# A change to a kernel

A Trainium2 kernel in raw Bass. Each change is traced through the code before it is run; then its result is given, and at the end why.

## The inputs

From the reference program:

~~~python
kernel_name = 'mk_adaln_d1_jaxref_r4_9c84b6'
~~~

The reference program's inputs, by name, type and shape:

~~~text
L0_attn_X: float32 [4, 512, 512]
L0_attn_W_in: float32 [1536, 512]
L0_attn_b_in: float32 [1536]
L0_attn_W_out: float32 [512, 512]
L0_attn_b_out: float32 [512]
L0_ffn_gate_w: float32 [64, 512]
L0_ffn_gu_w: float32 [64, 256, 512]
L0_ffn_dp_w: float32 [64, 512, 128]
L0_ffn_sh_gate_w: float32 [128, 512]
L0_ffn_sh_up_w: float32 [128, 512]
L0_ffn_sh_down_w: float32 [512, 128]
L0_ffn_sh_gate1_w: float32 [1, 512]
L0_c: float32 [4, 512]
L0_wmod: float32 [512, 3072]
~~~

## The kernel

This version passes the check below. Parts that the changes do not touch are left out, as marked.

~~~python
from contextlib import ExitStack
import numpy as np
import concourse.bass as bass
from concourse import mybir
ALU = mybir.AluOpType
ACT = mybir.ActivationFunctionType
F32 = mybir.dt.float32
BF16 = mybir.dt.bfloat16
I32 = mybir.dt.int32
U32 = mybir.dt.uint32
P = 128
BATCH = 4
SEQ = 512
D = 512
KC = D // P
TPB = SEQ // P
TOKENS = BATCH * SEQ
TILES = TOKENS // P
ROT = D // 2
HALF = ROT // 2
EXPERTS = 64
TOPK = 8
INNER = 128
EV = EXPERTS + 1
GU = 2 * INNER
WROW = KC * GU + D
WSLOTS = 4
SLOT_COLS = TOKENS // P
PAD_ID = TOKENS
ROWS = TOKENS + P
EXPERT_TILES = TOKENS * TOPK // P + EXPERTS
PLAN = EXPERT_TILES + 8
ROUND = 8
AHEAD = 5
YBUFS = 4
ROUNDS = EXPERT_TILES // ROUND
assert AHEAD <= ROUND == PLAN - EXPERT_TILES
DUMMY_COL = EV * SLOT_COLS
NMOD = 6
LN_EPS = 1e-5
NEG = -3.0e38
C_ID, C_TRI, C_TRI65, C_IOTA, C_FLAT = 0, 128, 256, 256 + EV, 256 + EV + EXPERTS
C_TOK = C_FLAT + PLAN
CONSTS = C_TOK + TILES
class Tally:
    def __init__(self, sem, start=0):
        self.sem, self.start, self.n = sem, start, 0
    def mark(self, ins):
        ins.then_inc(self.sem, 1)
        self.n += 1
        return self.start + self.n
def build(nc, x_in, w_in, b_col, b_row, w_out, b_out, gates, experts, c_t, w_mod, tables, rope_rows,
          rope_cols, out):
    slots = nc.dram_tensor("slot_table", [P * EXPERTS * SLOT_COLS, 2], I32)
    h2_rows = nc.dram_tensor("h2_rows", [ROWS, D], F32)
    acc = [nc.dram_tensor(f"ffn_sum{i}", [ROWS, D], F32) for i in range(2)]
    mod_rows = nc.dram_tensor("mod_rows", [BATCH, NMOD * D], F32)
    ctx = ExitStack()
    with ctx:
        def sb(name, shape, dt=F32):
            return ctx.enter_context(nc.sbuf_tensor(name, shape, dt))
        def sem(name):
            return ctx.enter_context(nc.semaphore(name))
# ... lines 64 to 86 left out
        xn = sb("xn", [P, TPB, D])
        h2 = sb("h2", [P, TPB, D])
        h2T = sb("h2T", [P, KC, SEQ])
        rows_a = sb("rows_a", [P, 3, D])
        rows_b = sb("rows_b", [P, 2, D])
        rows_g = sb("rows_g", [P, BATCH, D])
        gate_w = sb("gate_w", [P, KC, EV])
# ... lines 94 to 154 left out
        rounds_i = sb("rounds_i", [1, 1], I32)
        xg = [a[:, i, :] for a in (xn, h2) for i in range(TPB)]
        ids = [sb(f"ids{i}", [P, 2], I32) for i in range(ROUND)]
        xT = [h2T[:, i, :].rearrange("p (k t) -> p k t", k=KC) for i in range(4)]
# ... lines 159 to 162 left out
        sum_b = [front[:, TILES * D:].rearrange("p (g d) -> p g d", g=b_front)[:, g, :] if g < b_front else
                 wqkv[:, (g - b_front) * D:(g - b_front + 1) * D] for g in range(TILES)]
        modr = [h2[0:BATCH, 0:3, :], h2T[0:BATCH, 0:3, :]]
        bout_r = h2[0:BATCH, 3, :]
        first = [h2T[0:BATCH, 3, :], shared_inter[0:BATCH, :]]
        mod_t = [shared_w[0:BATCH, i * D:(i + 1) * D] for i in range(3)]
        bank = [ctx.enter_context(nc.psum_tensor(f"bank{i}", [P, 512], F32)) for i in range(8)]
# ... lines 170 to 180 left out
        s_rows_a = sem("s_rows_a")
        s_rows_b = sem("s_rows_b")
        s_rows_g = sem("s_rows_g")
        s_zero = sem("s_zero")
# ... lines 185 to 207 left out
        s_pres = sem("s_pres")
        s_res = sem("s_res")
        s_tpA = sem("s_tpA")
        s_hT = sem("s_hT")
# ... lines 212 to 220 left out
        s_as = sem("s_as")
        s_woa = sem("s_woa")
        s_o = sem("s_o")
        s_or = sem("s_or")
        s_mv2 = sem("s_mv2")
        s_xn2 = sem("s_xn2")
        s_h2m = sem("s_h2m")
        s_shw = sem("s_shw")
        s_shg = sem("s_shg")
# ... lines 230 to 233 left out
        s_shx = sem("s_shx")
        s_h2 = sem("s_h2")
        s_tpC = sem("s_tpC")
        s_h2T = sem("s_h2T")
        s_g = sem("s_g")
# ... lines 239 to 251 left out
        s_plan = sem("s_plan")
        s_w = sem("s_w")
        s_xg = [sem(f"s_xg{i}") for i in range(ROUND)]
        s_ids = sem("s_ids")
        s_T = sem("s_T")
        s_xT = sem("s_xT")
        s_G = sem("s_G")
        s_sl = sem("s_sl")
        s_in = sem("s_in")
        s_I = sem("s_I")
        s_iT = sem("s_iT")
        s_d = sem("s_d")
        s_y = sem("s_y")
        s_sc = [sem("s_sc0"), sem("s_sc1")]
        s_fl = [sem(f"s_fl{i}") for i in range(TILES // 2)]
        s_fs = sem("s_fs")
        s_fm = sem("s_fm")
        s_fo = sem("s_fo")
        s_out = sem("s_out")
        x_view = x_in.rearrange("(b i p) d -> b p i d", i=TPB, p=P)
        out_view = out.rearrange("(g p) d -> p g d", p=P)
        x_tiles = x[:, :].rearrange("p (g d) -> p g d", g=TILES)
        h2_view = h2_rows[0:TOKENS, :].rearrange("(b i p) d -> b p i d", i=TPB, p=P)
        acc_view = [a[0:TOKENS, :].rearrange("(g p) d -> p g d", p=P) for a in acc]
        ex_view = experts
        def x_at(g):
            return x[:, bass.ds(g * D, D)]
        def mod_row(m, b):
            return mod_rows[b, m * D:(m + 1) * D].unsqueeze(0).to_broadcast([P, D])
        def apart(eng):
            eng.nop(nofuse=True)
        def rounds_used(eng):
            return eng.value_load(rounds_i[0:1, 0:1], min_val=0, max_val=ROUNDS - 1) + 1
        block = ctx.enter_context(nc.Block())
        @block.sync
        def _(sp):
            sp.dma_start(cT[:, :], c_t).then_inc(s_small, 16)
            sp.dma_start(bqc[:, :], b_col).then_inc(s_small, 16)
            sp.dma_start(bout_r, b_out.to_broadcast([BATCH, D])).then_inc(s_small, 16)
            def load_wmod(m):
                sp.dma_start(wmod[m], w_mod[:, :, m * D:(m + 1) * D]).then_inc(s_wmod[m], 16)
            load_wmod(0)
            load_wmod(1)
            sp.dma_start(x_tiles[:, 0:TPB, :], x_view[0]).then_inc(s_x0, 16)
            sp.dma_start(const[:, :], tables).then_inc(s_const, 16)
            load_wmod(2)
            sp.dma_start(win[:, :, D:3 * D], w_in[:, :, D:3 * D]).then_inc(s_win[1], 16)
            sp.dma_start(bias_kv[:, :, :], b_row.unsqueeze(0).to_broadcast([P, 2, D])).then_inc(s_att, 16)
            sp.dma_start(kcos[:, :, :], rope_rows[0]).then_inc(s_att, 16)
            sp.dma_start(ksin[:, :, :], rope_rows[1]).then_inc(s_att, 16)
            sp.dma_start(win[:, :, 0:D], w_in[:, :, 0:D]).then_inc(s_win[0], 16)
            sp.dma_start(qcos[:, :], rope_cols[0]).then_inc(s_late, 16)
            sp.dma_start(qsin[:, :], rope_cols[1]).then_inc(s_late, 16)
            sp.dma_start(wo[:, :, :], w_out).then_inc(s_late, 16)
            sp.dma_start(gate_w[:, :, :], gates).then_inc(s_late, 16)
            def load_rows_a(b):
                for m in range(3):
                    sp.dma_start(rows_a[:, m, :], mod_row(m, b)).then_inc(s_rows_a, 16)
            def load_rows_b(b):
                for m in range(2):
                    sp.dma_start(rows_b[:, m, :], mod_row(3 + m, b)).then_inc(s_rows_b, 16)
            def store_rows(half):
                sp.wait_ge(s_modr, half + 1)
                sp.dma_start(mod_rows[:, :].rearrange("b (m d) -> b m d", m=NMOD)[:, 3 * half:3 * half + 3, :],
                             modr[half]).then_inc(s_modw, 16)
                sp.wait_ge(s_modw, 16 * (half + 1))
            store_rows(0)
            load_rows_a(0)
            sp.dma_start(x_tiles[:, TPB:2 * TPB, :], x_view[1]).then_inc(s_x1, 16)
            for m in range(3, NMOD):
                load_wmod(m)
            for b in range(2, BATCH):
                sp.dma_start(x_tiles[:, b * TPB:(b + 1) * TPB, :], x_view[b]).then_inc(s_xrest, 16)
            store_rows(1)
            load_rows_b(0)
            for b in range(BATCH):
                sp.dma_start(rows_g[:, b, :], mod_row(5, b)).then_inc(s_rows_g, 16)
            sp.dma_start(shared_w[:, :], experts[0]).then_inc(s_shw, 16)
            sp.wait_ge(s_fill, 2)
            sp.dma_start(slots[:, :].rearrange("(p c) w -> p c w", p=P), tbl[:, 0:EXPERTS * SLOT_COLS, :]).then_inc(s_prefill, 16)
            sp.dma_start(h2_rows[TOKENS:ROWS, :], zrow[:, :]).then_inc(s_zero, 16)
            for a in acc:
                sp.dma_start(a[:, :].rearrange("(g p) d -> p g d", p=P),
                             zrow[:, :].unsqueeze(1).to_broadcast([P, ROWS // P, D])).then_inc(s_zero, 16)
            for b in range(BATCH):
                if b + 1 < BATCH:
                    sp.wait_ge(s_woa, KC * (b + 1))
                    sp.wait_ge(s_res, TPB * (b + 1))
                    load_rows_a(b + 1)
                sp.wait_ge(s_h2, TPB * (b + 1))
                sp.dma_start(h2_view[b], h2[:, :, :]).then_inc(s_h2w, 16)
                if b + 1 < BATCH:
                    load_rows_b(b + 1)
            def load_w(e):
                slot = (e & (WSLOTS - 1)) * WROW
                sp.dma_start(wqkv[:, bass.ds(slot, WROW)], ex_view[bass.ds(e, 1)].rearrange("o p w -> (o p) w")).then_inc(s_w, 16)
            for e in range(1, WSLOTS + 1):
                if e > 1:
                    sp.wait_ge(s_w, 16 * (e - 1))
                load_w(e)
            for done in s_scat:
                sp.wait_ge(done, 16 * TOPK * TILES // 2)
            for i in range(4):
                n = EXPERTS * SLOT_COLS // 4
                sp.dma_start(tbl[:, SLOT_COLS + i * n:SLOT_COLS + (i + 1) * n, :],
                             slots[:, :].rearrange("(p c) w -> p c w", p=P)[:, i * n:(i + 1) * n, :]).then_inc(s_tbl[i], 16)
            sp.wait_ge(s_plan, 2)
            with sp.Fori(WSLOTS + 1, EV) as e:
                done = sp.value_load(cum_i[0:1, bass.ds(e - WSLOTS, 1)], min_val=1, max_val=EXPERT_TILES)
                sp.wait_ge(s_d, done)
                apart(sp)
                sp.wait_ge(s_w, 16 * e - 16)
                apart(sp)
                load_w(e)
            sp.wait_ge(s_w, 16 * EXPERTS)
            used = rounds_used(sp)
            for added in s_sc:
                sp.wait_ge(added, used * (16 * ROUND // 2))
            apart(sp)
            for g in range(0, TILES, 2):
# ... lines 372 to 380 left out
        def _(pool):
            pool.memset(tbl[:, :, :], 0).then_inc(s_pres, 1)
            pool.memset(zrow[:, :], 0.0).then_inc(s_fill, 1)
            pool.wait_ge(s_pres, 1)
            pool.iota(tbl[:, :, 0], pattern=[[0, DUMMY_COL + 1]], base=PAD_ID, channel_multiplier=1).then_inc(s_fill, 1)
            PRES = 2 * TPB
            def residual(b):
                t = Tally(s_pres, PRES * b + 1)
                for i in range(TPB):
                    g = x_at(b * TPB + i)
                    pool.wait_ge(s_rows_a, 48 * (b + 1))
                    pool.wait_ge(s_xn, TPB * b + i + 1)
                    if i:
                        pool.wait_ge(s_res, TPB * b + i)
                    elif not (isinstance(b, int) and b == 0):
                        pool.wait_ge(s_res, TPB * b)
                    apart(pool)
                    a = t.mark(pool.tensor_tensor(pool_t, xn[:, i, :], rows_a[:, 1, :], ALU.mult))
                    c = t.mark(pool.tensor_tensor(g, g, rows_a[:, 2, :], ALU.add))
                    pool.wait_ge(s_pres, c)
                    apart(pool)
                    pool.tensor_tensor(g, g, pool_t, ALU.add).then_inc(s_res, 1)
            def scatter(b):
                for i in range(TPB):
                    pool.wait_ge(s_place, 2 * (b + 1 + (i if b == BATCH - 1 else 0)))
                    for k in range(TOPK):
                        pool.indirect_dma_start(
                            out=slots[:, :], out_offset=bass.IndirectOffsetOnAxis(ap=place[b % 2][:, i, k:k + 1], axis=0),
                            in_=pay[b % 2][:, i, k, :], in_offset=None).then_inc(s_scat[b % 2], 16)
            residual(0)
            residual(1)
            residual(2)
            pool.wait_ge(s_prefill, 16)
            scatter(0)
            residual(3)
            for b in range(1, BATCH):
                scatter(b)
            pool.wait_ge(s_tbl[0], 16)
            pool.wait_ge(s_plan, 2)
            pool.wait_ge(s_h2w, 16 * BATCH)
            pool.wait_ge(s_tpC, KC * BATCH)
            pool.wait_ge(s_zero, 48)
            def added(r, s, back):
                return 16 * (ROUND // 2) * r + 16 * (s // 2 - back // 2 + 1)
            def gather(t, r, s):
                col = pool.value_load(plan[0:1, 0, bass.ds(t, 1)], min_val=0, max_val=DUMMY_COL)
                if not (isinstance(t, int) and t < ROUND):
                    pool.wait_ge(s_sc[s % 2], added(r, s, ROUND))
                pool.tensor_copy(ids[s][:, :], tbl[:, bass.ds(col, 1), :].rearrange("p o w -> p (o w)")).then_inc(s_ids, 1)
                pool.wait_ge(s_ids, t + 1)
                if not (isinstance(t, int) and t < ROUND):
                    pool.wait_ge(s_T, t - ROUND + 1)
                apart(pool)
                pool.indirect_dma_start(
                    out=xg[s], out_offset=None, in_=h2_rows[:, :],
                    in_offset=bass.IndirectOffsetOnAxis(ap=ids[s][:, 0:1], axis=0)).then_inc(s_xg[s], 16)
            def add_rows(t, r, s):
                pool.wait_ge(s_y, t + 1)
                if not (isinstance(t, int) and t < 2):
                    pool.wait_ge(s_sc[s % 2], added(r, s, 2))
                apart(pool)
                pool.indirect_dma_start(
                    out=acc[s % 2][:, :], out_offset=bass.IndirectOffsetOnAxis(ap=ids[s][:, 0:1], axis=0),
                    in_=yb[s % YBUFS], in_offset=None, compute_op=ALU.add).then_inc(s_sc[s % 2], 16)
            for n in range(AHEAD):
                gather(n, 0, n)
            for i in range(1, 4):
                pool.wait_ge(s_tbl[i], 16)
            def round_pool(r):
                for s in range(ROUND):
                    n = s + AHEAD
                    gather(r * ROUND + n, r + n // ROUND, n % ROUND)
                    add_rows(r * ROUND + s, r, s)
# ... lines 454 to 460 left out
            for g in range(TILES):
                pool.wait_ge(s_fl[g // 2], 32)
                pool.tensor_tensor(sum_a[:, g, :], sum_a[:, g, :], sum_b[g], ALU.add).then_inc(s_fs, 1)
        @block.scalar
        def _(sc):
            sc.wait_ge(s_small, 48)
            sc.activation(silu_c[:, :], cT[:, :], ACT.Silu).then_inc(s_silu, 1)
            def take_root(b, n):
                sc.wait_ge(s_var[n], b + 1)
                sc.activation(root[:, n, :], var[:, n, :], ACT.Sqrt).then_inc(s_root[n], 1)
            def norm1(b):
                take_root(b, 0)
                sc.wait_ge(s_mv, b + 1)
                if not (isinstance(b, int) and b == 0):
                    sc.wait_ge(s_tpA, KC * b)
                    sc.wait_ge(s_res, TPB * b)
                for i in range(TPB):
                    sc.activation(xn[:, i, :], x_at(b * TPB + i), ACT.Identity, bias=shift[:, i:i + 1],
                                  scale=rstd[:, i:i + 1]).then_inc(s_xn, 1)
            def turned_h(b):
                sc.wait_ge(s_modv, 1)
                if b:
                    sc.wait_ge(s_q, KC * b)
                for c in range(KC):
                    sc.wait_ge(s_tpA, KC * b + c + 1)
                    at = c * BATCH + b
                    sc.activation(hT[:, c, :], bank[c % 2][:, :], ACT.Identity, bias=firstc[:, at:at + 1],
                                  scale=firstc[:, KC * BATCH + at:KC * BATCH + at + 1]).then_inc(s_hT, 1)
            def key_norms(b):
                for i in range(TPB):
                    sc.wait_ge(s_kro, TPB * b + i + 1)
                    if i == 0 and b:
                        sc.wait_ge(s_rn, b)
                    if i == 0 and b >= 3:
                        sc.wait_ge(s_shi, b - 2)
                    if i or b:
                        sc.wait_ge(s_ksq, TPB * b + i)
                    sc.activation(square_junk, kb, ACT.Square, accum_out=ksq[:, i:i + 1]).then_inc(s_ksq, 1)
                take_root(b, 2)
            def take_q(b):
                if b:
                    sc.wait_ge(s_o, TPB * b)
                for c in range(KC):
                    sc.wait_ge(s_q, KC * b + c + 1)
                    sc.activation(qT[:, c, :], bank[4 + c % 2][:, :], ACT.Identity,
                                  bias=bqc[:, c:c + 1]).then_inc(s_qT, 1)
            def norm2(b):
                if b:
                    sc.wait_ge(s_h2w, 16 * b)
                take_root(b, 1)
                sc.wait_ge(s_mv2, b + 1)
                for i in range(TPB):
                    sc.activation(h2[:, i, :], x_at(b * TPB + i), ACT.Identity, bias=shift2[:, i:i + 1],
                                  scale=rstd2[:, i:i + 1]).then_inc(s_xn2, 1)
            def turned_h2(b):
                if b:
                    sc.wait_ge(s_shg, b)
                for c in range(KC):
                    sc.wait_ge(s_tpC, KC * b + c + 1)
                    at = c * BATCH + b
                    sc.activation(h2T[:, c, :], bank[c % 2][:, :], ACT.Identity, scale=secondc[:, at:at + 1],
                                  bias=secondc[:, KC * BATCH + at:KC * BATCH + at + 1]).then_inc(s_h2T, 1)
            def exponents(b):
                if b:
                    sc.wait_ge(s_place, 2 * b)
                sc.wait_ge(s_top, b + 1)
                for i in range(TPB):
                    sc.activation(etop[:, i, :], topv[:, i, :], ACT.Exp, bias=ntop[:, i:i + 1],
                                  accum_out=esum[:, i:i + 1]).then_inc(s_ex, 1)
                if b:
                    sc.wait_ge(s_gate, b)
                sc.activation(esh[:, :], logit[:, :, 0], ACT.Exp, scale=-1.0).then_inc(s_ex, 1)
            def shared_silu(b):
                sc.wait_ge(s_shg, b + 1)
                if b:
                    sc.wait_ge(s_shi, b)
                sc.wait_ge(s_ksq, TPB * min(b + 3, BATCH))
                sc.activation(shared_act[:, :], bank[2][:, :], ACT.Silu).then_inc(s_shs, 1)
            norm1(0)
            turned_h(0)
            key_norms(0)
            norm1(1)
            take_q(0)
            turned_h(1)
            key_norms(1)
            for b in range(BATCH):
                if b + 2 < BATCH:
                    norm1(b + 2)
                norm2(b)
                if b + 1 < BATCH:
                    take_q(b + 1)
                if b + 2 < BATCH:
                    turned_h(b + 2)
                    key_norms(b + 2)
                turned_h2(b)
                exponents(b)
                shared_silu(b)
            def take_x(t, s):
                sc.wait_ge(s_T, t + 1)
                if not (isinstance(t, int) and t < 4):
                    sc.wait_ge(s_G, t - 3)
                sc.activation(h2T[:, s % 4, :], bank[s % 2][:, :], ACT.Copy).then_inc(s_xT, 1)
            def silu(t, s):
                sc.wait_ge(s_G, t + 1)
                if not (isinstance(t, int) and t < 2):
                    sc.wait_ge(s_in, t - 1)
                sc.activation(act[s % 2], bank[2 + s % 2][:, 0:INNER], ACT.Silu).then_inc(s_sl, 1)
            def round_act(r):
                for s in range(ROUND):
                    take_x(r * ROUND + s + 1, s + 1)
                    silu(r * ROUND + s, s)
            take_x(0, 0)
            round_act(0)
            sc.wait_ge(s_plan, 2)
            used = rounds_used(sc)
            with sc.Fori(1, ROUNDS) as r:
                with sc.If(r < used):
                    round_act(r)
        @block.vector
        def _(ve):
            def step(t, ins):
                ve.wait_ge(t.sem, t.mark(ins))
            t0 = Tally(s_v)
            ve.memset(ones_bf[:, :], 1.0).then_inc(s_cst, 1)
            ve.memset(ones1[:, :], 1.0).then_inc(s_cst, 1)
            ve.memset(mask[:, :, 0:1], 1.0).then_inc(s_cst, 1)
            ve.memset(seen[:, TPB, :], 0.0).then_inc(s_cst, 1)
            ve.wait_ge(s_const, 16)
            ve.tensor_copy(tri_bf[:, :], const[:, C_TRI:C_TRI + P]).then_inc(s_cst, 1)
            def one_over_root(t, n, to):
                step(t, ve.reciprocal(to, root[:, n, :]))
                step(t, ve.tensor_tensor(corr[:, n, :], to, to, ALU.mult))
                step(t, ve.tensor_tensor(corr[:, n, :], corr[:, n, :], var[:, n, :], ALU.mult))
                step(t, ve.tensor_scalar(corr[:, n, :], corr[:, n, :], -0.5, 1.5, ALU.mult, ALU.add))
            def stats1(b):
                t = Tally(s_vl, (2 * TPB + 5) * b)
                if not (isinstance(b, int) and b == 0):
                    ve.wait_ge(s_xn, TPB * b)
                    ve.wait_ge(s_mv, b)
                for i in range(TPB):
                    a = t.mark(ve.bn_stats(stats[:, i, :], x_at(b * TPB + i)))
                for i in range(TPB):
                    ve.wait_ge(s_vl, a - TPB + 1 + i)
                    apart(ve)
                    c = t.mark(ve.bn_aggr(mean_var[:, i, :], stats[:, i, :]))
                ve.wait_ge(s_vl, c)
                ve.tensor_scalar(var[:, 0, :], mean_var[:, :, 1], LN_EPS, None, ALU.add).then_inc(s_var[0], 1)
                ve.wait_ge(s_root[0], b + 1)
                one_over_root(t, 0, rstd[:, :])
                step(t, ve.tensor_tensor(rstd[:, :], rstd[:, :], corr[:, 0, :], ALU.mult))
                ve.scalar_tensor_tensor(out=shift[:, :], in0=mean_var[:, :, 0], scalar=-1.0, in1=rstd[:, :],
                                        op0=ALU.mult, op1=ALU.mult).then_inc(s_mv, 1)
# ... lines 613 to 615 left out
            t0.mark(ve.tensor_copy(first[0], mod_bank[0]))
            step(t0, ve.tensor_scalar(first[1], mod_bank[1], 1.0, None, ALU.add))
            ve.nop().then_inc(s_first, 1)
            ve.wait_ge(s_modT, 1)
            ve.tensor_copy(firstc[:, :], bank[2][:, 0:2 * KC * BATCH]).then_inc(s_modv, 1)
            def away_from_zero(m, to):
                g = mod_bank[m]
                ve.wait_ge(s_mod, m + 1)
                t0.mark(ve.tensor_scalar(mod_t[0], g, 0.0, 2.0, ALU.is_ge, ALU.mult))
                step(t0, ve.tensor_scalar(mod_t[2], g, -1.0, 0.25, ALU.mult, ALU.max))
                step(t0, ve.tensor_tensor(mod_t[1], g, mod_t[2], ALU.max))
                step(t0, ve.tensor_scalar(mod_t[2], mod_t[0], -1.0, None, ALU.add))
                step(t0, ve.tensor_tensor(to, mod_t[2], mod_t[1], ALU.mult))
            away_from_zero(2, modr[0][:, 0, :])
            step(t0, ve.tensor_tensor(mod_t[0], bout_r, first[0], ALU.add))
            t0.mark(ve.tensor_tensor(modr[0][:, 1, :], modr[0][:, 0, :], first[1], ALU.mult))
            step(t0, ve.tensor_tensor(modr[0][:, 2, :], modr[0][:, 0, :], mod_t[0], ALU.mult))
            ve.nop().then_inc(s_modr, 1)
            VA = TPB * 6 + 4
            VQ = 4 + 1
            def keys_values(b):
                t = Tally(s_va, VA * b)
                for i in range(TPB):
                    ve.wait_ge(s_kv, 2 * TPB * b + 2 * i + 1)
                    if i or not (isinstance(b, int) and b == 0):
                        ve.wait_ge(s_ksq, TPB * b + i)
                        ve.wait_ge(s_kvp, TPB * b + i)
                    t.mark(ve.tensor_tensor(kb, bank[2][:, :], bias_kv[:, 0, :], ALU.add))
                    ve.wait_ge(s_va, t.start + t.n)
                    ve.nop().then_inc(s_kvr, 1)
# ... lines 646 to 648 left out
                    step(t, ve.tensor_tensor(kb[:, 0:ROT], kb[:, 0:ROT], kcos[:, i, :], ALU.mult))
                    step(t, ve.tensor_tensor(kb[:, 0:ROT], kb[:, 0:ROT], rope_t[:, 0:ROT], ALU.add))
                    ve.nop().then_inc(s_kro, 1)
                    ve.wait_ge(s_kv, 2 * TPB * b + 2 * i + 2)
                    step(t, ve.tensor_tensor(vb, bank[3][:, :], bias_kv[:, 1, :], ALU.add))
                    ve.nop().then_inc(s_kvr, 1)
                    if i == 0 and not (isinstance(b, int) and b == 0):
# ... lines 656 to 666 left out
            def rope_queries(b):
                t = Tally(s_vq, VQ * b)
                ve.wait_ge(s_qT, KC * b + 2)
                if not (isinstance(b, int) and b == 0):
                    ve.wait_ge(s_qro, 2 * b)
                t.mark(ve.tensor_tensor(rope_q[0], qT[:, 1, :], qsin[:, :], ALU.mult))
                c = t.mark(ve.tensor_tensor(rope_q[1], qT[:, 0, :], qsin[:, :], ALU.mult))
                ve.wait_ge(s_vq, c)
                t.mark(ve.tensor_tensor(qT[:, 0, :], qT[:, 0, :], qcos[:, :], ALU.mult))
                c = t.mark(ve.tensor_tensor(qT[:, 1, :], qT[:, 1, :], qcos[:, :], ALU.mult))
                ve.wait_ge(s_vq, c)
                ve.tensor_tensor(qT[:, 0, :], qT[:, 0, :], rope_q[0], ALU.subtract).then_inc(s_qro, 1)
                ve.tensor_tensor(qT[:, 1, :], qT[:, 1, :], rope_q[1], ALU.add).then_inc(s_qro, 1)
                assert t.n == VQ - 1, t.n
            def weigh_w_out(b):
                t = Tally(s_vq, VQ * b + VQ - 1)
                ve.wait_ge(s_as, b + 1)
                ve.wait_ge(s_rows_a, 48 * (b + 1))
                if not (isinstance(b, int) and b == 0):
                    ve.wait_ge(s_woa, KC * b)
                step(t, ve.tensor_copy(asum[:, :], bank[6][:, 0:KC]))
                if not (isinstance(b, int) and b == 0):
                    ve.wait_ge(s_o, TPB * b)
                for k in range(KC):
                    ve.scalar_tensor_tensor(out=woa[:, k, :], in0=wo[:, k, :], scalar=asum[:, k:k + 1],
                                            in1=rows_a[:, 0, :], op0=ALU.mult, op1=ALU.mult).then_inc(s_woa, 1)
            VD = 1 + TPB * TOPK + 6
            def read_ranks(b):
                t = Tally(s_vd, VD * b)
                if b >= 2:
                    ve.wait_ge(s_scat[b % 2], 16 * TOPK * TPB * (b // 2))
                ve.wait_ge(s_rk, TPB * (b + 1))
                step(t, ve.tensor_copy(rank_all[:, :, :].rearrange("p i e -> p (i e)"), bank[6][:, 8:8 + TPB * EV]))
                ve.nop().then_inc(s_rd, 1)
                return t
            def pick_ranks(t, i):
                for k in range(TOPK):
                    c = t.mark(ve.scalar_tensor_tensor(
                        out=pick[:, k, :], in0=const[:, C_IOTA:C_IOTA + EXPERTS], scalar=topif[:, i, k:k + 1],
                        in1=rank_all[:, i, 1:EV], op0=ALU.is_equal, op1=ALU.mult,
                        accum_out=rank_f[:, i, k:k + 1]))
                ve.wait_ge(s_vd, c)
            def make_pairs(t, b, i=None):
                at, n = (slice(None), TPB) if i is None else (slice(i, i + 1), 1)
                if i is None or i == 0:
                    t.mark(ve.reciprocal(rsum[:, :], esum[:, :]))
                step(t, ve.tensor_copy(rank_i[:, at, :], rank_f[:, at, :]))
                t.mark(ve.tensor_scalar(place_r[:, at, :], rank_i[:, at, :], P - 1, 10, ALU.bitwise_and, ALU.logical_shift_left))
                t.mark(ve.tensor_scalar(place_q[:, at, :], rank_i[:, at, :], 7, None, ALU.logical_shift_right))
                step(t, ve.tensor_scalar(place_e[:, at, :], idx_i[:, at, :], 4, None, ALU.logical_shift_left))
                step(t, ve.tensor_tensor(place_q[:, at, :], place_q[:, at, :], place_e[:, at, :], ALU.bitwise_or))
                ve.tensor_tensor(place[b % 2][:, at, :], place_q[:, at, :], place_r[:, at, :], ALU.bitwise_or).then_inc(s_place, 1)
                ids_at = C_TOK + b * TPB + (i or 0)
                t_ids = const[:, ids_at:ids_at + n].unsqueeze(2).to_broadcast([P, n, TOPK])
                ve.tensor_copy(pay[b % 2][:, at, :, 0], t_ids).then_inc(s_pay, 1)
                ve.wait_ge(s_pay, b + 1 + (i or 0))
                ve.tensor_tensor(pay[b % 2][:, at, :, 1].bitcast(F32), etop[:, at, :],
                                 rsum[:, at].unsqueeze(2).to_broadcast([P, n, TOPK]), ALU.mult).then_inc(s_place, 1)
                assert t.n == VD or i is not None, t.n
            VB = 3 * TPB + 5
            def add_x(b):
                t = Tally(s_vb, VB * b)
                early = b and b < BATCH - 1
                if early:
                    find = read_ranks(b - 1)
                    pick_ranks(find, 0)
                if b:
                    ve.wait_ge(s_mv2, b)
                    ve.wait_ge(s_xn2, TPB * b)
                for i in range(TPB):
                    g = x_at(b * TPB + i)
                    if early and i + 1 < TPB:
                        pick_ranks(find, i + 1)
                    elif early:
                        make_pairs(find, b - 1)
                    ve.wait_ge(s_o, TPB * b + i + 1)
                    ve.wait_ge(s_res, TPB * b + i + 1)
                    step(t, ve.tensor_tensor(g, bank[4 + i % 2][:, :], g, ALU.add))
                    ve.nop().then_inc(s_or, 1)
                    step(t, ve.bn_stats(stats2[:, i, :], g))
                    apart(ve)
                    step(t, ve.bn_aggr(mean_var2[:, i, :], stats2[:, i, :]))
                ve.tensor_scalar(var[:, 1, :], mean_var2[:, :, 1], LN_EPS, None, ALU.add).then_inc(s_var[1], 1)
                ve.wait_ge(s_root[1], b + 1)
                one_over_root(t, 1, rstd2[:, :])
                step(t, ve.tensor_tensor(rstd2[:, :], rstd2[:, :], corr[:, 1, :], ALU.mult))
                ve.scalar_tensor_tensor(out=shift2[:, :], in0=mean_var2[:, :, 0], scalar=-1.0,
                                        in1=rstd2[:, :], op0=ALU.mult, op1=ALU.mult).then_inc(s_mv2, 1)
                assert t.n == VB
            def finish_h2(b):
                ve.wait_ge(s_rows_b, 32 * (b + 1))
                ve.wait_ge(s_tpC, KC * (b + 1))
                for i in range(TPB):
                    ve.wait_ge(s_xn2, TPB * b + i + 1)
                    ve.tensor_tensor(h2[:, i, :], h2[:, i, :], rows_b[:, 0, :], ALU.mult).then_inc(s_h2m, 1)
                    ve.wait_ge(s_h2m, TPB * b + i + 1)
                    ve.tensor_tensor(h2[:, i, :], h2[:, i, :], rows_b[:, 1, :], ALU.add).then_inc(s_h2, 1)
            VC = 2 + 4 * TPB + 4
            def choose(b):
                t = Tally(s_vc, VC * b)
                if b:
                    ve.wait_ge(s_rk, TPB * b)
                    ve.wait_ge(s_ex, (TPB + 1) * b)
                step(t, ve.tensor_copy(seen[:, 0, :], seen[:, TPB, :]))
                ve.wait_ge(s_g, TPB * (b + 1))
                step(t, ve.tensor_copy(logit[:, :, :].rearrange("p i e -> p (i e)"), bank[7][:, 0:TPB * EV]))
                apart(ve)
                for i in range(TPB):
                    c = t.mark(ve.max(topv[:, i, :], logit[:, i, 1:EV]))
                ve.wait_ge(s_vc, c)
                ve.tensor_scalar(ntop[:, :], topv[:, :, 0], -1.0, None, ALU.mult).then_inc(s_top, 1)
                for i in range(TPB):
                    t.mark(ve.match_replace(replaced[:, i, :], topv[:, i, :], logit[:, i, 1:EV], NEG))
                ve.wait_ge(s_vc, t.start + t.n)
                step(t, ve.tensor_tensor(mask[:, :, 1:EV], replaced[:, :, :], logit[:, :, 1:EV], ALU.not_equal))
                for i in range(TPB):
                    step(t, ve.tensor_tensor(seen[:, i + 1, :], seen[:, i, :], mask[:, i, :], ALU.add))
                    ve.nop().then_inc(s_mask, 1)
                for i in range(TPB):
                    c = t.mark(ve.max_index(topi[:, i, :], topv[:, i, :], logit[:, i, 1:EV]))
                ve.wait_ge(s_vc, c)
                t.mark(ve.tensor_copy(topif[:, :, :], topi[:, :, :]))
                t.mark(ve.tensor_copy(idx_i[:, :, :], topi[:, :, :]))
                ve.wait_ge(s_ex, (TPB + 1) * (b + 1))
                step(t, ve.tensor_scalar(sh1[:, :], esh[:, :], 1.0, None, ALU.add))
                ve.reciprocal(gate_sh[:, b * TPB:(b + 1) * TPB], sh1[:, :]).then_inc(s_gate, 1)
                assert t.n == VC, t.n
            def shared_inner(b):
                ve.wait_ge(s_shs, b + 1)
                if b:
                    ve.wait_ge(s_shd, TPB * b)
                ve.tensor_tensor(shared_inter[:, :], bank[3][:, :], shared_act[:, :], ALU.mult).then_inc(s_shi, 1)
            def shared_sum(b):
                ve.wait_ge(s_rows_g, 16 * BATCH)
                for i in range(TPB):
                    g = b * TPB + i
                    ve.wait_ge(s_shd, g + 1)
                    if g:
                        ve.wait_ge(s_shx, g)
                    ve.scalar_tensor_tensor(out=shared_out, in0=bank[2 + i % 2][:, :], scalar=gate_sh[:, g:g + 1],
                                            in1=rows_g[:, b, :], op0=ALU.mult, op1=ALU.mult).then_inc(s_sht, 1)
                    ve.wait_ge(s_sht, g + 1)
                    ve.tensor_tensor(x_at(g), x_at(g), shared_out, ALU.add).then_inc(s_shx, 1)
            ve.wait_ge(s_att, 16 * 3)
            keys_values(0)
            ve.wait_ge(s_x1, 16)
            stats1(1)
            away_from_zero(5, modr[1][:, 2, :])
            t0.mark(ve.tensor_scalar(modr[1][:, 0, :], mod_bank[4], 1.0, None, ALU.add))
            step(t0, ve.tensor_copy(modr[1][:, 1, :], mod_bank[3]))
            ve.nop().then_inc(s_modr, 1)
            ve.wait_ge(s_late, 16 * 4)
            rope_queries(0)
            ve.wait_ge(s_modT, 2)
            ve.tensor_copy(secondc[:, :], bank[0][:, 0:2 * KC * BATCH]).then_inc(s_modv, 1)
            weigh_w_out(0)
            keys_values(1)
            ve.wait_ge(s_xrest, 16 * (BATCH - 2))
            for b in range(BATCH):
                if b + 2 < BATCH:
                    stats1(b + 2)
                add_x(b)
                if b + 1 < BATCH:
                    rope_queries(b + 1)
                if b == BATCH - 2:
                    choose(b)
                if b and b < BATCH - 1:
                    shared_sum(b - 1)
                if b + 1 < BATCH:
                    weigh_w_out(b + 1)
                if b + 2 < BATCH:
                    keys_values(b + 2)
                if b != BATCH - 2:
                    choose(b)
                if b >= BATCH - 2:
                    find = read_ranks(b)
                    for i in range(TPB):
                        pick_ranks(find, i)
                        if b == BATCH - 1:
                            make_pairs(find, b, i)
                    if b < BATCH - 1:
                        make_pairs(find, b)
                finish_h2(b)
                if b == BATCH - 1:
                    shared_sum(b - 1)
                shared_inner(b)
            ve.wait_ge(s_cnt, 1)
            step(t0, ve.tensor_copy(count_i[:, :], bank[6][0:EV, 0:1]))
            step(t0, ve.tensor_scalar(count_f[:, :], count_i[:, :], float(P - 1), None, ALU.add))
            step(t0, ve.tensor_copy(count_i[:, :], count_f[:, :]))
            step(t0, ve.tensor_scalar(tiles_i[:, :], count_i[:, :], 7, None, ALU.logical_shift_right))
            step(t0, ve.tensor_copy(tiles_f[:, :], tiles_i[:, :]))
            step(t0, ve.tensor_scalar(tiles_f[:, :], tiles_f[:, :], 1.0, None, ALU.max))
            step(t0, ve.memset(tiles_f[0:1, :], 0.0))
            step(t0, ve.tensor_scalar(col_step[:, :], tiles_f[:, :], -1.0, float(SLOT_COLS), ALU.mult, ALU.add))
            ve.tensor_copy(tiles_f[:, :], tiles_f[:, :]).then_inc(s_ntile, 1)
            ve.wait_ge(s_cum, 1)
            step(t0, ve.tensor_copy(cum[:, :], bank[6][0:EV, 1:2]))
            t0.mark(ve.tensor_copy(cum_i[:, :], bank[6][0:1, 8:8 + EV]))
            step(t0, ve.tensor_scalar(rounds_f[:, :], bank[6][0:1, 8 + EV - 1:8 + EV], -1.0, None, ALU.add))
            step(t0, ve.tensor_copy(rounds_i[:, :], rounds_f[:, :]))
            step(t0, ve.tensor_scalar(rounds_i[:, :], rounds_i[:, :], ROUND.bit_length() - 1, None, ALU.logical_shift_right))
            ve.tensor_scalar(past[:, :], const[0:EV, C_FLAT:C_FLAT + PLAN], cum[:, 0:1], None, ALU.is_ge).then_inc(s_past, 1)
            ve.wait_ge(s_flat, 1)
            t0.mark(ve.tensor_tensor(plan_f[:, 0, :], bank[7][0:1, 0:PLAN], const[0:1, C_FLAT:C_FLAT + PLAN], ALU.add))
            step(t0, ve.tensor_scalar(plan_f[:, 1, :], bank[7][0:1, 256:256 + PLAN], float(EV - 1), None, ALU.min))
            step(t0, ve.tensor_scalar(plan_f[:, 0, :], plan_f[:, 0, :], float(DUMMY_COL), None, ALU.min))
            ve.tensor_copy(plan[:, 0, :], plan_f[:, 0, :]).then_inc(s_plan, 1)
            ve.tensor_copy(plan[:, 1, :], plan_f[:, 1, :]).then_inc(s_plan, 1)
            shared_sum(BATCH - 1)
            def gated(t, s):
                ve.wait_ge(s_sl, t + 1)
                if not (isinstance(t, int) and t < 2):
                    ve.wait_ge(s_I, t - 1)
                ve.scalar_tensor_tensor(out=inter[s % 2], in0=bank[2 + s % 2][:, INNER:GU],
                                        scalar=ids[s][:, 1:2].bitcast(F32), in1=act[s % 2],
                                        op0=ALU.mult, op1=ALU.mult).then_inc(s_in, 1)
            def take_y(t, r, s):
                ve.wait_ge(s_d, t + 1)
                if not (isinstance(t, int) and t < YBUFS):
                    ve.wait_ge(s_sc[s % 2], 16 * (ROUND // 2) * r + 16 * (s // 2 - YBUFS // 2 + 1))
                ve.tensor_copy(yb[s % YBUFS], bank[4 + s % 2][:, :]).then_inc(s_y, 1)
            def take_inter(t, s):
                ve.wait_ge(s_I, t + 1)
                if not (isinstance(t, int) and t < 2):
                    ve.wait_ge(s_d, t - 1)
                ve.tensor_copy(iT[s % 2], bank[6 + s % 2][:, 0:P]).then_inc(s_iT, 1)
            def round_ve(r):
                for s in range(ROUND):
                    t = r * ROUND + s
                    if not (isinstance(t, int) and t < 2):
                        take_y(t - 2, r if s >= 2 else r - 1, (s - 2) % ROUND)
                    if not (isinstance(t, int) and t < 1):
                        take_inter(t - 1, (s - 1) % 2)
                    gated(t, s)
# ... lines 902 to 910 left out
            for g in range(TILES):
                ve.wait_ge(s_fs, g + 1)
                ve.tensor_tensor(sum_a[:, g, :], sum_a[:, g, :], rows_g[:, g // TPB, :], ALU.mult).then_inc(s_fm, 1)
                ve.wait_ge(s_fm, g + 1)
                ve.tensor_tensor(x_at(g), x_at(g), sum_a[:, g, :], ALU.add).then_inc(s_fo, 1)
        @block.tensor
        def _(pe):
            pe.wait_ge(s_silu, 1)
            def modulate(m):
                pe.wait_ge(s_wmod[m], 16)
                for k in range(KC):
                    mm = pe.matmul(mod_bank[m], silu_c[:, k * BATCH:(k + 1) * BATCH], wmod[m][:, k, :],
                                   start=(k == 0), stop=(k == KC - 1))
                mm.then_inc(s_mod, 1)
# ... lines 925 to 959 left out
            def queries(b):
                for c in range(KC):
                    if c < 2 and b:
                        pe.wait_ge(s_or, TPB * b)
                    if c >= 2:
                        pe.wait_ge(s_qT, KC * b + c - 1)
                    for k in range(KC):
                        mm = pe.matmul(bank[4 + c % 2][:, :], win[:, k, c * P:(c + 1) * P], hT[:, k, :],
                                       start=(k == 0), stop=(k == KC - 1))
                    mm.then_inc(s_q, 1)
            def sum_keys(b):
                pe.wait_ge(s_rn, b + 1)
                pe.wait_ge(s_kvp, TPB * (b + 1))
                if b:
                    pe.wait_ge(s_woa, KC * b)
                if b >= 2:
                    pe.wait_ge(s_rd, b - 1)
                for c in range(KC):
                    for i in range(TPB):
                        mm = pe.matmul(bank[6][:, c:c + 1], kv[:, i, c * P:(c + 1) * P], krn[:, i:i + 1],
                                       start=(i == 0), stop=(i == TPB - 1))
                mm.then_inc(s_as, 1)
            def project(b):
                pe.wait_ge(s_qT, KC * (b + 1))
                pe.wait_ge(s_qro, 2 * (b + 1))
                pe.wait_ge(s_woa, KC * (b + 1))
                for i in range(TPB):
                    if i >= 2:
                        pe.wait_ge(s_or, TPB * b + i - 1)
                    for k in range(KC):
                        mm = pe.matmul(bank[4 + i % 2][:, :], qT[:, k, i * P:(i + 1) * P], woa[:, k, :],
                                       start=(k == 0), stop=(k == KC - 1))
                    mm.then_inc(s_o, 1)
            def turn_h2(b):
                pe.wait_ge(s_xn2, TPB * (b + 1))
                pe.wait_ge(s_hT, KC * min(b + 3, BATCH))
                if b:
                    pe.wait_ge(s_h2T, KC * b)
                for c in range(KC):
                    if c >= 2:
                        pe.wait_ge(s_h2T, KC * b + c - 1)
                    for i in range(TPB):
                        mm = pe.transpose(bank[c % 2][:, i * P:(i + 1) * P], h2[:, i, c * P:(c + 1) * P], ident)
                    mm.then_inc(s_tpC, 1)
            def score(b):
                pe.wait_ge(s_h2T, KC * (b + 1))
                if b:
                    pe.wait_ge(s_top, b)
                for i in range(TPB):
                    for k in range(KC):
                        mm = pe.matmul(bank[7][:, i * EV:(i + 1) * EV], h2T[:, k, i * P:(i + 1) * P], gate_w[:, k, :],
                                       start=(k == 0), stop=(k == KC - 1))
                    mm.then_inc(s_g, 1)
            def shared_gate_up(b):
                pe.wait_ge(s_shw, 16)
                pe.wait_ge(s_kvr, 2 * TPB * min(b + 3, BATCH))
                if b:
                    pe.wait_ge(s_sht, TPB * b)
                for j in range(2):
                    for k in range(KC):
                        at = k * GU + j * INNER
                        mm = pe.matmul(bank[2 + j][:, :], shared_w[:, at:at + INNER], h2T[:, k, :],
                                       start=(k == 0), stop=(k == KC - 1))
                mm.then_inc(s_shg, 1)
            def shared_down(b):
                pe.wait_ge(s_shi, b + 1)
                for i in range(TPB):
                    if i >= 2:
                        pe.wait_ge(s_sht, TPB * b + i - 1)
                    pe.matmul(bank[2 + i % 2][:, :], shared_inter[:, i * P:(i + 1) * P], shared_w[:, KC * GU:WROW],
                              start=True, stop=True).then_inc(s_shd, 1)
            def rank(b):
                pe.wait_ge(s_woa, KC * min(b + 2, BATCH))
                if b:
                    pe.wait_ge(s_rd, b)
                for i in range(TPB):
                    pe.wait_ge(s_mask, TPB * b + i + 1)
                    o = bank[6][:, 8 + i * EV:8 + (i + 1) * EV]
                    pe.matmul(o, tri_bf[:, :], mask[:, i, :], start=True, stop=False)
                    pe.matmul(o, ones_bf[:, :], seen[:, i, :], start=False, stop=True).then_inc(s_rk, 1)
            turn_h(0)
            pe.wait_ge(s_win[1], 16)
            keys_values(0)
            for m in range(3, NMOD):
                modulate(m)
            pe.wait_ge(s_modr, 1)
            pe.wait_ge(s_win[0], 16)
            queries(0)
            pe.wait_ge(s_modr, 2)
            for m in range(2):
                for c in range(KC):
                    at = (m * KC + c) * BATCH
                    mm = pe.transpose(bank[0][:, at:at + BATCH], modr[1][:, m, c * P:(c + 1) * P], ident[0:BATCH, 0:BATCH])
            mm.then_inc(s_modT, 1)
            sum_keys(0)
            pe.wait_ge(s_modv, 2)
            turn_h(1)
            keys_values(1)
            pe.wait_ge(s_late, 16 * 4)
            pe.wait_ge(s_cst, 5)
            for b in range(BATCH):
                project(b)
                if b + 1 < BATCH:
                    queries(b + 1)
                if b == BATCH - 2:
                    turn_h2(b)
                    score(b)
                if b and b < BATCH - 1:
                    shared_down(b - 1)
                if b + 1 < BATCH:
                    sum_keys(b + 1)
                if b + 2 < BATCH:
                    turn_h(b + 2)
                    keys_values(b + 2)
                if b != BATCH - 2:
                    turn_h2(b)
                    score(b)
                if b >= BATCH - 2:
                    rank(b)
                if b == BATCH - 1:
                    shared_down(b - 1)
                shared_gate_up(b)
                if b < BATCH - 2:
                    rank(b)
            pe.wait_ge(s_rd, BATCH)
            pe.matmul(bank[6][0:EV, 0:1], seen[:, TPB, :], ones_bf[:, 0:1], start=True, stop=True).then_inc(s_cnt, 1)
            pe.wait_ge(s_ntile, 1)
            pe.matmul(bank[6][0:EV, 1:2], const[0:EV, C_TRI65:C_TRI65 + EV], tiles_f[:, :], start=True, stop=True)
            pe.matmul(bank[6][0:1, 8:8 + EV], tiles_f[:, :], const[0:EV, C_TRI65:C_TRI65 + EV],
                      start=True, stop=True).then_inc(s_cum, 1)
            pe.wait_ge(s_past, 1)
            pe.matmul(bank[7][0:1, 0:PLAN], col_step[:, :], past[:, :], start=True, stop=True)
            pe.matmul(bank[7][0:1, 256:256 + PLAN], ones1[0:EV, :], past[:, :], start=True, stop=True).then_inc(s_flat, 1)
            shared_down(BATCH - 1)
            def turn(t, r, s):
                pe.wait_ge(s_xg[s], 16 * (r + 1))
                if not (isinstance(t, int) and t < 2):
                    pe.wait_ge(s_xT, t - 1)
                for k in range(KC):
                    mm = pe.transpose(bank[s % 2][:, k * P:(k + 1) * P], xg[s][:, k * P:(k + 1) * P], ident)
                mm.then_inc(s_T, 1)
            def gate_up(t, s, w):
                for k in range(KC):
                    mm = pe.matmul(bank[2 + s % 2][:, 0:GU], xT[s % 4][:, k, :], wqkv[:, bass.ds(w + k * GU, GU)],
                                   start=(k == 0), stop=(k == KC - 1))
                mm.then_inc(s_G, 1)
            def down(t, s, w):
                pe.wait_ge(s_iT, t + 1)
                if not (isinstance(t, int) and t < 2):
                    pe.wait_ge(s_y, t - 1)
                pe.matmul(bank[4 + s % 2][:, :], iT[s % 2], wqkv[:, bass.ds(w + KC * GU, D)],
                          start=True, stop=True).then_inc(s_d, 1)
            def turn_inter(t, s):
                pe.wait_ge(s_in, t + 1)
                if not (isinstance(t, int) and t < 2):
                    pe.wait_ge(s_iT, t - 1)
                pe.transpose(bank[6 + s % 2][:, 0:P], inter[s % 2], ident).then_inc(s_I, 1)
            def expert_of(t):
                e = pe.value_load(plan[0:1, 1, bass.ds(t, 1)], min_val=1, max_val=EXPERTS)
                return (e & (WSLOTS - 1)) * WROW, e * 16
# ... lines 1120 to 1188 left out
def kernel(**inputs):
    import concourse.bacc as _bacc
    from concourse.bass_utils import run_bass_kernel_spmd as _run
    nc = _bacc.Bacc("TRN2", target_bir_lowering=False, num_devices=1)
    arrays, args = {}, []
    for name, a in _layout(inputs).items():
        arrays[f"in_{name}"] = a
        args.append(nc.dram_tensor(f"in_{name}", a.shape, mybir.dt.from_np(a.dtype), kind="ExternalInput").ap())
    out = nc.dram_tensor("out_dram", (TOKENS, D), F32, kind="ExternalOutput").ap()
    build(nc, *args, out)
    r = _run(nc, [arrays], core_ids=[0])
    return r.results[0]["out_dram"].reshape(BATCH, SEQ, D)
~~~

## The check

Each version is built for the chip and then run in the instruction-level simulator with its race detector on. The run must end, and the outputs must be finite and agree with the reference within bounds. A version can fail by a data race, a semaphore race, a deadlock, NaN or inf, wrong values, a read of memory that it has not written, or a refusal by the build. The simulator fills memory that was never written with NaN and refuses most reads of bytes that still belong to an earlier tile.

## Change 1, to the kernel above

~~~diff
--- before.py
+++ after.py
@@ -280,6 +280,13 @@
             return mod_rows[b, m * D:(m + 1) * D].unsqueeze(0).to_broadcast([P, D])
         def apart(eng):
             eng.nop(nofuse=True)
+        def finish_h2(eng, b):
+            eng.wait_ge(s_rows_b, 32 * (b + 1))
+            eng.wait_ge(s_tpC, KC * (b + 1))
+            for i in range(TPB):
+                eng.tensor_tensor(h2[:, i, :], h2[:, i, :], rows_b[:, 0, :], ALU.mult).then_inc(s_h2m, 1)
+                eng.wait_ge(s_h2m, TPB * b + i + 1)
+                eng.tensor_tensor(h2[:, i, :], h2[:, i, :], rows_b[:, 1, :], ALU.add).then_inc(s_h2, 1)
         def rounds_used(eng):
             return eng.value_load(rounds_i[0:1, 0:1], min_val=0, max_val=ROUNDS - 1) + 1
         block = ctx.enter_context(nc.Block())
@@ -410,11 +417,15 @@
             residual(0)
             residual(1)
             residual(2)
+            finish_h2(pool, 0)
             pool.wait_ge(s_prefill, 16)
             scatter(0)
+            finish_h2(pool, 1)
             residual(3)
-            for b in range(1, BATCH):
-                scatter(b)
+            scatter(1)
+            finish_h2(pool, 2)
+            scatter(2)
+            scatter(3)
             pool.wait_ge(s_tbl[0], 16)
             pool.wait_ge(s_plan, 2)
             pool.wait_ge(s_h2w, 16 * BATCH)
@@ -552,9 +563,12 @@
                 if b + 2 < BATCH:
                     turned_h(b + 2)
                     key_norms(b + 2)
+                if b == BATCH - 1:
+                    shared_silu(b - 1)
                 turned_h2(b)
                 exponents(b)
-                shared_silu(b)
+                if b != BATCH - 2:
+                    shared_silu(b)
             def take_x(t, s):
                 sc.wait_ge(s_T, t + 1)
                 if not (isinstance(t, int) and t < 4):
@@ -753,14 +767,6 @@
                 ve.scalar_tensor_tensor(out=shift2[:, :], in0=mean_var2[:, :, 0], scalar=-1.0,
                                         in1=rstd2[:, :], op0=ALU.mult, op1=ALU.mult).then_inc(s_mv2, 1)
                 assert t.n == VB
-            def finish_h2(b):
-                ve.wait_ge(s_rows_b, 32 * (b + 1))
-                ve.wait_ge(s_tpC, KC * (b + 1))
-                for i in range(TPB):
-                    ve.wait_ge(s_xn2, TPB * b + i + 1)
-                    ve.tensor_tensor(h2[:, i, :], h2[:, i, :], rows_b[:, 0, :], ALU.mult).then_inc(s_h2m, 1)
-                    ve.wait_ge(s_h2m, TPB * b + i + 1)
-                    ve.tensor_tensor(h2[:, i, :], h2[:, i, :], rows_b[:, 1, :], ALU.add).then_inc(s_h2, 1)
             VC = 2 + 4 * TPB + 4
             def choose(b):
                 t = Tally(s_vc, VC * b)
@@ -826,6 +832,8 @@
                 if b + 2 < BATCH:
                     stats1(b + 2)
                 add_x(b)
+                if b == BATCH - 1:
+                    shared_inner(b - 1)
                 if b + 1 < BATCH:
                     rope_queries(b + 1)
                 if b == BATCH - 2:
@@ -846,10 +854,11 @@
                             make_pairs(find, b, i)
                     if b < BATCH - 1:
                         make_pairs(find, b)
-                finish_h2(b)
                 if b == BATCH - 1:
+                    finish_h2(ve, b)
                     shared_sum(b - 1)
-                shared_inner(b)
+                if b != BATCH - 2:
+                    shared_inner(b)
             ve.wait_ge(s_cnt, 1)
             step(t0, ve.tensor_copy(count_i[:, :], bank[6][0:EV, 0:1]))
             step(t0, ve.tensor_scalar(count_f[:, :], count_i[:, :], float(P - 1), None, ALU.add))
@@ -1059,6 +1068,8 @@
             pe.wait_ge(s_cst, 5)
             for b in range(BATCH):
                 project(b)
+                if b == BATCH - 1:
+                    shared_gate_up(b - 1)
                 if b + 1 < BATCH:
                     queries(b + 1)
                 if b == BATCH - 2:
@@ -1078,7 +1089,8 @@
                     rank(b)
                 if b == BATCH - 1:
                     shared_down(b - 1)
-                shared_gate_up(b)
+                if b != BATCH - 2:
+                    shared_gate_up(b)
                 if b < BATCH - 2:
                     rank(b)
             pe.wait_ge(s_rd, BATCH)
~~~

### Trace

1. The hunks, in the diff's order.
   - Shared helpers: `finish_h2(eng, b)` is now a common function over `h2`, `rows_b`, `s_rows_b`, `s_tpC`, `s_h2m`, `s_h2`. The wait on `s_xn2` is gone.
   - Pool: the order becomes `residual(0..2)`, `finish_h2(pool, 0)`, `scatter(0)`, `finish_h2(pool, 1)`, `residual(3)`, `scatter(1)`, `finish_h2(pool, 2)`, `scatter(2)`, `scatter(3)`.
   - Scalar: `shared_silu(2)` moves into trip 3, before `turned_h2(3)` (bank[2], `shared_act`, `s_shs`).
   - Vector: the old `finish_h2` is removed, `shared_inner(2)` moves behind `add_x(3)`, and only `finish_h2(ve, 3)` stays.
   - Tensor: `shared_gate_up(2)` moves behind `project(3)` (banks 2 and 3, `h2T`, `s_shg`).
   - The sync block is untouched.

2. Operands and names. `finish_h2` uses `eng.tensor_tensor` on `h2` and `rows_b`, both from `sb(...)`, so they are SBUF float32. The Trainium skill's PSUM page bars GpSimd only from PSUM, and no bank is an operand here. The engine is passed as an argument and all names are bound before use. The operands are legal.

3. Does the lost `s_xn2` wait open a race on `h2`? Vector used to wait `TPB * b + i + 1`. The helper still waits `s_tpC >= KC * (b + 1)`. `turn_h2(b)` begins with `pe.wait_ge(s_xn2, TPB * (b + 1))`, and its fourth increment comes on the last transpose of that batch. For b=0, `s_tpC >= 4` implies `s_xn2 >= 4`; for b=3, 16 implies 16. The ScalarE writes and the transposes' reads both lie before the multiply, so `pe.wait_ge(s_xn2, TPB * (b + 1))` covers the loss.

4. Do two engines now incrementing `s_h2m` and `s_h2` make an ambiguous wait? Pool would take `s_h2m` to 12 and Vector would take it from 13 to 16. Vector's first increment needs `s_tpC >= 16`, hence `s_xn2 >= 16`, hence `norm2(3)`, which waits `s_h2w >= 48`. The third store is issued after `sp.wait_ge(s_h2, 12)`, and Pool's twelfth add comes after its last `s_h2m` wait. The handover is ordered. The GpSimd page's warning about cores running ahead between consecutive Pool instructions is met for the multiply and add by `eng.wait_ge(s_h2m, TPB * b + i + 1)`.

5. Can Pool reach `finish_h2(pool, 0)`? Each engine has its own instruction stream, so a Pool wait holds everything behind it. Three residuals stand in front. In `residual(b)` every i waits:
   `pool.wait_ge(s_rows_a, 48 * (b + 1))`.
   The needed values are 48, 96 and 144 for b = 0, 1, 2.

6. Who raises `s_rows_a`? `load_rows_a(b)` issues three DMAs of 16 each, so 48 per call. Before the loop, sync calls `load_rows_a(0)`: total 48. The loop runs:
   - b=0: waits `s_woa >= 4` and `s_res >= 4`, then `load_rows_a(1)`: total 96. Next comes `sp.wait_ge(s_h2, TPB * (b + 1))`, which is `s_h2 >= 4`.
   - b=1: waits `s_woa >= 8` and `s_res >= 8`, then `load_rows_a(2)`: total 144.
   Thus the 144 that `residual(2)` needs is issued by sync only after `s_h2 >= 4`.

7. Who raises `s_h2` to 4? In the earlier code Vector did so at the end of its trip 0, independent of Pool's `residual(2)`. After the change the only producers are `finish_h2(pool, 0)`, `finish_h2(pool, 1)`, `finish_h2(pool, 2)` and `finish_h2(ve, 3)`. The first four increments are in `finish_h2(pool, 0)`, placed after `residual(2)`.

8. Running it by hand. Pool completes `residual(0)` with `s_rows_a` = 48 and `s_res` = 4. Sync passes `s_woa >= 4` once `weigh_w_out(0)` is done, then loads rows for batch 1, reaching 96. Pool completes `residual(1)`, `s_res` = 8. Pool enters `residual(2)`, i=0, and waits for 144. Sync stands at `s_h2 >= 4` with `s_h2` = 0. Pool needs sync's `load_rows_a(2)`; sync needs Pool's `finish_h2(pool, 0)`. Neither can move.

9. Can another producer break the cycle? Vector's `finish_h2(ve, 3)` also raises `s_h2`, but it needs `s_tpC >= 16`, hence `norm2(3)` and `s_h2w >= 48`, and the first `h2` store sits behind the same sync wait. `load_rows_a` is local to the sync block, and the sync lines left out follow its loop, after the stuck wait. The scalar block is printed and issues no DMA. The omitted parts of `turn_h`, `keys_values` and `round_pe` belong to other engines' compute; the printed chain does not rest on them. ScalarE also stops, at `norm2(1)` on `s_h2w >= 16`.

10. The later placement. `finish_h2(pool, 1)` stands before `residual(3)`, which agrees with sync: `load_rows_a(3)` follows `s_h2 >= 8`. The same relation demands `finish_h2(pool, 0)` before `residual(2)`, and that pair is reversed.

11. The moved shared-expert calls for b=2. `shared_gate_up(2)` reads `h2T` after `project(3)` and ahead of `turn_h2(3)`. `turned_h2(3)` overwrites `h2T` only after `sc.wait_ge(s_shg, 3)`, which that call supplies. `shared_inner(2)` behind `add_x(3)` needs `s_shs >= 3`, which ScalarE gives in trip 3 after `norm2(3)`; `norm2(3)` needs `add_x(3)`, already issued. No cycle shows here, and in any case trip 3 lies past the stop.

12. Weighing. Ownership of `h2` and the two shared semaphores is ordered. The loop between `pool.wait_ge(s_rows_a, 144)` and `sp.wait_ge(s_h2, 4)` is certain on every schedule and is met in the first batches, before any moved elementwise work runs. The forecast is a deadlock.

Verdict before the run: it deadlocks (chance of passing: 2 in 100).

### Result

The version deadlocked.

~~~text
DeadlockException: Deadlock detected!
simulate(): machine quiescent with 50 timeline(s) still parked — deadlock:
  core 0 I-102: parked on SemWait { wait: SyncWait { sync_type: semaphore, id: 178, ant_name: Some("s_h2"), wait_mode: sem_ge_imm, wait_value: Some(4), wait_reg: None }, receive_overhead_ns: 0 }
  core 0 I-1689: parked on SemWait { wait: SyncWait { sync_type: semaphore, id: 152, ant_name: Some("s_res"), wait_mode: sem_ge_imm, wait_value: Some(12), wait_reg: None }, receive_overhead_ns: 8 }
  core 0 I-2641: parked on SemWait { wait: SyncWait { sync_type: semaphore, id: 148, ant_name: Some("s_root1"), wait_mode: sem_ge_imm, wait_value: Some(2), wait_reg: None }, receive_overhead_ns: 7 }
[cut]
~~~

## Trying a fix

Steps 6 to 8 found it: I-102 parks on `s_h2` at 4, sync's wait ahead of `load_rows_a(2)`, while Pool's `residual(2)` needs `s_rows_a` 144 first. I-1689's `s_res` 12 is `norm1(3)` waiting for that residual. The repair is to run `finish_h2(pool, 0)` before `residual(2)`.

~~~diff
--- before.py
+++ after.py
@@ -417,6 +417,6 @@
             residual(0)
             residual(1)
+            finish_h2(pool, 0)
             residual(2)
-            finish_h2(pool, 0)
             pool.wait_ge(s_prefill, 16)
             scatter(0)
~~~

`finish_h2(pool, 0)` needs `s_tpC` 4, hence `turned_h(2)` and `norm1(2)`, which need only `s_res` 8. It then raises `s_h2` to 4, and sync can load the rows for `residual(2)`. Batches 1 and 2 already follow this order. The risk is a wait that the deadlock hid, in the moved calls for batch 2 or in left-out lines; the printed waits there form no cycle, so a pass is likely. Chance of passing: 88 in 100.

The patched version passed the check.

The pass confirms that the deadlock is gone; the patched version was not run on a chip. The patch cures the cycle and keeps `finish_h2` for batches 0 to 2 on Pool. It puts `residual(2)` behind nothing new, as its rows already waited for `s_h2` at 4. Leaving batch 0's call on VectorE would mend it too, giving up part of the change. "Batches 1 and 2 already follow this order" holds for batch 1 alone: no `residual(4)` exists. "need only `s_res` 8" is false: `norm1(2)` also waits for `s_tpA` at 8.

## Why change 1 failed

Each engine runs its own stream in order, as step 5 says, so a wait also holds back every signal queued behind it. Before the change VectorE raised `s_h2` for batch 0 from a queue that did not need `residual(2)` to do so. A chip would hang too (not run): the Trainium skill's page on debugging hangs lists unsatisfiable semaphore waits as a cause.

The trace in hindsight. Steps 6 to 8 decided it, and step 10 named the reversed pair that the patch exchanges. Step 12 holds: no moved `finish_h2` call runs, and the moved shared calls lie in trip 3, which no queue reaches. Step 9 is false in "ScalarE also stops, at `norm2(1)` on `s_h2w >= 16`": in trip 1 ScalarE runs `norm1(3)` first, and its `sc.wait_ge(s_res, TPB * b)` at 12 never passes, as I-1689 shows. The verdict does not rest on that sentence. Step 9 set the left-out parts aside instead of guessing. The doubts closed in steps 3, 4 and 11 lie past the stop; the deadlock does not test them, but the patched version keeps those lines and passed the simulator. No second fault was named, and none showed.

To carry over. When work that signals a semaphore moves to another engine's queue, list the waits now ahead of it there and check that none depends, directly or through other queues, on a signal of the moved work.
